# A change to a kernel

A Trainium2 kernel in raw Bass. Each change is traced through the code before it is run; then its result is given, and at the end why.

## The inputs

From the reference program:

~~~python
kernel_name = 'mk_prb_d1_jaxref_r8_d39e0a'
_drawn_inputs = setup_inputs
def setup_inputs(seed: int=0):
    np.random.seed(seed)
    _w = jnp.asarray
    def _L0_attn_setup():
        import jax, jax.numpy as jnp
        import numpy as np
        NUM_BUCKETS = 63
        def _rp_bucket(N):
            rel = jnp.arange(N)[None, :] - jnp.arange(N)[:, None]
            half = NUM_BUCKETS // 2
            return (jnp.clip(rel, -half, half) + half).astype(jnp.int32)
        key = jax.random.key(seed)
        ks = jax.random.split(key, 7)
        B, N, C, H = (4, 128, 128, 16)
        hd = C // H
        g = lambda k, shp, sc: jax.random.normal(k, shp, jnp.float32) * sc
        return {'x': g(ks[0], (B, N, C), 1.0), 'w_qkv': g(ks[1], (3 * C, C), C ** (-0.5)), 'w_proj': g(ks[2], (C, C), C ** (-0.5)), 'b_proj': jnp.zeros((C,), jnp.float32), 'rpe_q_table': g(ks[3], (H, hd, NUM_BUCKETS), 0.02), 'rpe_k_table': g(ks[4], (H, hd, NUM_BUCKETS), 0.02), 'rpe_v_table': g(ks[5], (H, NUM_BUCKETS, hd), 0.02)}
    _L0_attn_in = _L0_attn_setup()
    def _L0_ffn_setup():
        import jax, jax.numpy as jnp
        import numpy as np
        E = 64
        K = 6
        CAP = 64
        ROUTE_SCALE = 1.0
        key = jax.random.key(seed)
        ks = jax.random.split(key, 9)
        B, S, D, I = (2, 128, 128, 88)
        SI = 2 * I
        s = 0.02
        return {'x': jax.random.normal(ks[0], (B, S, D), jnp.float32), 'gate_w': jax.random.normal(ks[1], (E, D), jnp.float32) * s, 'gate_b': jnp.zeros((E,), jnp.float32), 'w1': jax.random.normal(ks[2], (E, I, D), jnp.float32) * s, 'w2': jax.random.normal(ks[3], (E, D, I), jnp.float32) * s, 'w3': jax.random.normal(ks[4], (E, I, D), jnp.float32) * s, 'ws1': jax.random.normal(ks[5], (SI, D), jnp.float32) * s, 'ws2': jax.random.normal(ks[6], (D, SI), jnp.float32) * s, 'ws3': jax.random.normal(ks[7], (SI, D), jnp.float32) * s}
    _L0_ffn_in = _L0_ffn_setup()
    _d = {'L0_attn_x': _L0_attn_in['x'], 'L0_attn_w_qkv': _L0_attn_in['w_qkv'], 'L0_attn_w_proj': _L0_attn_in['w_proj'], 'L0_attn_b_proj': _L0_attn_in['b_proj'], 'L0_attn_rpe_q_table': _L0_attn_in['rpe_q_table'], 'L0_attn_rpe_k_table': _L0_attn_in['rpe_k_table'], 'L0_attn_rpe_v_table': _L0_attn_in['rpe_v_table'], 'L0_ffn_gate_w': _L0_ffn_in['gate_w'], 'L0_ffn_gate_b': _L0_ffn_in['gate_b'], 'L0_ffn_w1': _L0_ffn_in['w1'], 'L0_ffn_w2': _L0_ffn_in['w2'], 'L0_ffn_w3': _L0_ffn_in['w3'], 'L0_ffn_ws1': _L0_ffn_in['ws1'], 'L0_ffn_ws2': _L0_ffn_in['ws2'], 'L0_ffn_ws3': _L0_ffn_in['ws3']}
    _x0 = _d['L0_attn_x']
    _d['L0_attn_x'] = jax.random.normal(jax.random.fold_in(jax.random.key(seed), 1), (4, 1024, 128), dtype=_x0.dtype)
    del _x0
    return _d
def setup_inputs(seed=0):
    import zlib
    import numpy as np
    out = dict(_drawn_inputs(seed))
    spreads = {'L0_attn_b_proj': (0.0, 0.367), 'L0_ffn_gate_b': (0.0, 0.8)}
    factors = {'L0_attn_rpe_q_table': 39.96,
     'L0_attn_rpe_k_table': 64.0,
     'L0_attn_rpe_v_table': 16.493,
     'L0_ffn_gate_w': 8.0,
     'L0_ffn_w1': 8.0,
     'L0_ffn_w2': 8.0,
     'L0_ffn_w3': 8.0,
     'L0_ffn_ws1': 8.0,
     'L0_ffn_ws2': 8.0,
     'L0_ffn_ws3': 8.0}
    for name, (base, spread) in spreads.items():
        noise = np.random.default_rng([zlib.crc32(name.encode()), seed]).standard_normal(out[name].shape)
        drawn = base * np.exp(spread * noise) if base else spread * noise
        out[name] = jnp.asarray(drawn.astype(out[name].dtype))
    for name, factor in factors.items():
        out[name] = (out[name] * factor).astype(out[name].dtype)
    return out
~~~

## The kernel

This version passes the check below. Parts that the changes do not touch are left out, as marked.

~~~python
from contextlib import ExitStack
import concourse.bass as bass
from concourse import mybir
F32 = mybir.dt.float32
BF16 = mybir.dt.bfloat16
I32 = mybir.dt.int32
ALU = mybir.AluOpType
ACT = mybir.ActivationFunctionType
AX = mybir.AxisListType
P = 128
COMBOS = 6
K_PART = [0, 0, 1, 1, 0, 2]
Q_PART = [0, 1, 0, 1, 2, 0]
TILE = 32
WIN = 3 * TILE
DIST = 4 * TILE - 1
ROW_M = 64
ROW_C = 67
ROW_K = 73
ROWS = 76
# ... lines 21 to 24 left out
def wait(eng, sem, value):
    if not isinstance(value, int) or value > 0:
        eng.wait_ge(sem, value)
# ... lines 28 to 33 left out
def value_kind(variant, s):
    if variant == 0:
        return 0
    if variant == 1:
# ... lines 38 to 45 stand in the diff
    G = T // 512
    H = 16
    HD = C // H
    HEADS = B * H
    NJ = N // P
    E = gate_b.shape[1]
    I = w1.shape[2]
    SC = float(HD) ** -0.5
    TOPK, CAP = 6, 64
# ... lines 55 to 57 left out
    with ctx:
        def sb(name, shape, dt=F32):
            return ctx.enter_context(nc.sbuf_tensor(name, shape, dt))
        def sem(name):
            return ctx.enter_context(nc.semaphore(name))
        def dram(name, shape, dt=F32):
            return nc.dram_tensor(name, shape, dt, kind="Internal").ap()
        q_stack = dram("q_stack", [H * HD, COMBOS, T], BF16)
# ... lines 66 to 72 stand in the diff
        dp_d = dram("dp_d", [DIST, DROW])
        xb_d = dram("xb_d", [E * CAP, C])
        yb_d = dram("yb_d", [E * CAP, C])
# ... lines 76 to 82 stand in the diff
        Qs = sb("Qs", [ROWS, 4, N], BF16)
        Ks = sb("Ks", [ROWS, 4, 2, N], BF16)
        Ksf = Ks[:, :, :, :].rearrange("p a b c -> p (a b c)")
        Qsf = Qs[:, :, :].rearrange("p a b -> p (a b)")
        tab = sb("tab", [ROWS, 4, 2, P], BF16)
        WT = sb("WT", [P, 4, NJ, WIN])
        Vst = sb("Vst", [P, 2, NJ, 8, 9])
        dq_e = sb("dq_e", [P, N])
        dq_s = sb("dq_s", [P, N])
        aj_e = sb("aj_e", [P, NJ, P])
        pa_s = sb("pa_s", [P, NJ, P])
        dp_e = sb("dp_e", [P, N])
        dp_s = sb("dp_s", [P, N])
# ... lines 96 to 99 left out
        ident = sb("ident", [P, P])
        zcol = sb("zcol", [P, 1])
# ... lines 102 to 104 left out
        yg = sb("yg", [P, TOPK, C])
# ... lines 106 to 108 left out
        ew2 = sb("ew2", [P, 2, 2 * C])
        exb = sb("exb", [P, 2, C])
        def cut(t, at, shape, dt=F32):
            n = 1
            for s in shape[1:]:
                n *= s
            w = n if dt == F32 else n // 2
            a = t[:, at:at + w]
            if dt != F32:
                a = a.bitcast(dt)
            names = " ".join("abcd"[:len(shape) - 1])
            kw = {"abcd"[k]: shape[k + 1] for k in range(len(shape) - 1)}
            return (a.rearrange(f"p ({names}) -> p {names}", **kw) if len(shape) > 2 else a), at + w
        at = 0
        LG, at = cut(PT, at, [P, NB, E])
        RB, at = cut(PT, at, [P, NB, E])
        RC, at = cut(PT, at, [P, NB, E])
        RD, at = cut(PT, at, [P, NB, E])
        ONf = ON[:, :, :].rearrange("p a b -> p (a b)")
        at = 0
        RV66, at = cut(ONf, at, [P, NB, E + 2])
        maskb, at = cut(ONf, at, [P, NB, E], BF16)
# ... lines 131 to 153 stand in the diff
        at = 0
        HG, at = cut(WTf, at, [P, 2, 512])
        wq_s, at = cut(WTf, at, [P, 3 * C + E])
        ws1_s, at = cut(WTf, at, [P, 2 * I])
        ws3_s, at = cut(WTf, at, [P, 2 * I])
        ws2_s, at = cut(WTf, at, [P, 2, C])
        bp_s, at = cut(WTf, at, [P, C])
        cqk, at = cut(WTf, at, [P, 2, 2 * H])
        st6, at = cut(WTf, at, [P, NB, 6])
        mean, at = cut(WTf, at, [P, NB])
# ... lines 164 to 189 stand in the diff
        xt_psum, xt_ready, qk_psum, qf_ready, kf_ready = (
            sem("xt_psum"), sem("xt_ready"), sem("qk_psum"), sem("qf_ready"), sem("kf_ready"))
        vg_psum, vg_copied = sem("vg_psum"), sem("vg_copied")
# ... lines 193 to 199 stand in the diff
            sem("route_max"), sem("route_exp"), sem("mask_ready"), sem("pos_psum"), sem("pos_read"),
            sem("idx_ready"), sem("wts_ready"))
        stack_in = [sem(f"stack_in{r}") for r in range(4)]
        wt_in = [sem(f"wt_in{r}") for r in range(4)]
        s1_ready, s1_read, s2_ready, s2_read = (
            sem("s1_ready"), sem("s1_read"), sem("s2_ready"), sem("s2_read"))
        accT_psum, mparts_ready, mrow_psum, mrow_ready = (
            sem("accT_psum"), sem("mparts_ready"), sem("mrow_psum"), sem("mrow_ready"))
        dq_psum, dq_copied, dq_out, dq_in = sem("dq_psum"), sem("dq_copied"), sem("dq_out"), sem("dq_in")
        aj_psum, aj_copied, aj_out = sem("aj_psum"), sem("aj_copied"), sem("aj_out")
        pa_out = [sem("pa_out0"), sem("pa_out1")]
        pa_in = sem("pa_in")
# ... lines 212 to 223 left out
        def iterations(eng, body):
# ... lines 225 to 229 left out
            yield
            with eng.Fori(HALF_LOOPS, LOOPS) as i:
                for r in range(4):
# ... lines 233 to 250 stand in the diff
            sp.dma_start(bp_s, b_proj.partition_broadcast(P)).then_inc(w_in, 16)
            sp.dma_start(gb_s, gate_b.partition_broadcast(P)).then_inc(w_in, 16)
# ... lines 253 to 264 stand in the diff
            sp.dma_start(dp_d[:, N:DROW], Z[0:DIST, 0:P]).then_inc(zeros_out, 16)
            sp.dma_start(pa_d.rearrange("(a p) n -> p a n", p=P), Z[:, :].rearrange("p (a n) -> p a n", n=P)).then_inc(zeros_out, 16)
            for n in range(E * CAP // 1024):
                sp.dma_start(xb_d[n * 1024:(n + 1) * 1024, :].rearrange("(p a) n -> p (a n)", p=P),
                             Z[:, :]).then_inc(zeros_out, 16)
            Zb = Z[0:H, :].bitcast(BF16)
# ... lines 271 to 298 stand in the diff
            def load_stacks(i, c):
                h, r = (4 * i + c) % HEADS, c % 4
                b, hh = batch_of(h), h % H
                tok = bass.ds(b * N, N)
                qs = q_stack.rearrange("(h d) n t -> h (d n) t", h=H)[bass.ds(hh, 1), :, tok].rearrange("a n t -> (a n) t")
                sp.dma_start(Qs[0:48, r, :], qs).then_inc(stack_in[r], 16)
                sp.dma_start(Qs[ROW_M:ROW_M + 9, r, :], q_far[bass.ds(hh, 1), :, tok].rearrange("a n t -> (a n) t")
                             ).then_inc(stack_in[r], 16)
                ks = k_stack.rearrange("(h d) n t -> h (d n) t", h=H)[bass.ds(hh, 1), :, tok].rearrange("a n t -> (a n) t")
                kf = k_far[bass.ds(hh, 1), :, tok].rearrange("a (v n) t -> n (a v) t", v=2)
                for v in range(2):
# ... lines 310 to 316 stand in the diff
            def window_out(c, i, part):
                h = 4 * i + c
                sp.wait_ge(s2_read, SLOTS * h + 8 * part + 8)
                wait(sp, pa_in, 16 * h)
                for s in range(4):
                    src = rows(PT[:, :], 0, PT[TILE * s:TILE * s + TILE, 0:1].ap)
                    base = PT[TILE * s:TILE * s + TILE, TILE * s + 4 * part * (N + P):TILE * s + 4 * part * (N + P) + WIN]
                    src = rows(base, base.offset, [list(base.ap[0]), [N + P, 4], [1, WIN]])
                    sp.dma_start(shear(s, 4 * part, 4 * part + 4, pa_d), src).then_inc(pa_out[part], 16)
# ... lines 326 to 383 left out
            sp.wait_ge(ex_out, 32 * (E // 2))
            for p in range(2):
                sp.wait_ge(ew_in[p], 64 * (E // 4 + 1))
            for _ in steps:
                pass
            sp.wait_ge(stack_in[0], 96 * (HEADS // 4 + 1))
            ov = out.rearrange("b (j p) c -> p (b j) c", p=P)
            with sp.Fori(0, G) as g:
                sp.wait_ge(pj_add, g + 1)
                sp.dma_start(ov[:, bass.ds(g * 4, 4), :], X[:, bass.ds(g * 4, 4), :]).then_inc(stored, 16)
# ... lines 394 to 461 stand in the diff
                for k in range(TOPK):
                    pool.indirect_dma_start(
                        out=xb_d, out_offset=bass.IndirectOffsetOnAxis(ap=idx[:, blk, k:k + 1], axis=0),
                        in_=XNA[:, blk, :], in_offset=None, bounds_check=E * CAP - 1, oob_is_err=False,
                    ).then_inc(scattered, 16)
            pool.wait_ge(ex_out, 32 * (E // 2))
            pool.memset(yg[:, :, :], 0.0).then_inc(y_added, 1)
            for blk in range(NB):
# ... lines 470 to 479 left out
                pool.wait_ge(gathered, 16 * TOPK * (blk + 1))
# ... lines 481 to 483 left out
                ystep(4, yg[:, 0, :], yg[:, 0, :], yg[:, 2, :], ALU.add)
                ystep(5, X[:, blk, :], X[:, blk, :], yg[:, 0, :], ALU.add)
        @block.tensor
# ... lines 487 to 529 stand in the diff
                mm(PS[:, m, :], trib, maskb[:, 8 * m:8 * m + 8, :].rearrange("p a e -> p (a e)"), stop=False)
                mm(PS[:, m, :], oneb, prevb[:, 8 * m:8 * m + 8, :].rearrange("p a e -> p (a e)"),
                   start=False).then_inc(pos_psum, 1)
# ... lines 533 to 690 left out
            with pe.Fori(0, G) as g:
# ... lines 692 to 697 left out
                for q in range(4):
                    ins = mm(PS[:, 1, q * P:(q + 1) * P], accm[:, 1, q * P:(q + 1) * P], wp[:, :], start=q == 0)
                ins.then_inc(pj_y, 1)
        @block.scalar
# ... lines 702 to 725 stand in the diff
            act.wait_ge(wts_ready, 1)
            act.wait_ge(pads_set, 1)
            def exps(i, c, u):
# ... lines 729 to 731 left out
                if half == 0:
                    wait(act, pv_done, NJ * (h - 1) + J + 1)
                    wait(act, pa_out[J // 4], 64 * h)
# ... lines 735 to 761 left out
            with act.Fori(0, E // 4) as k:
                for p in range(2):
# ... lines 764 to 767 left out
                    act.activation(dq_e[0:I, 256 + p * P:256 + p * P + P], PS[0:I, 7, 0:P], ACT.Exp, scale=-1.0).then_inc(ex_e, 1)
            for _ in steps:
                pass
            with act.Fori(0, G) as g:
                act.wait_ge(pj_T, g + 1)
                act.wait_ge(pj_y, g)
                act.activation(accm[:, 1, 0:512], PS[:, 0, :], ACT.Copy).then_inc(pj_Tc, 1)
        @block.vector
        def _(dve):
            n = [0]
            def step(ins):
# ... lines 779 to 785 stand in the diff
            for a in range(2):
                ins = dve.tensor_copy(TV[:, :, 4 * a:4 * a + 4, :].rearrange("p h v d -> p v h d"),
                                      PS[:, a, :].rearrange("p (v h d) -> p v h d", v=4, h=H))
            ins.then_inc(tv_ready, 1)
            dve.wait_ge(x_in, 64)
            with dve.Fori(0, NB) as k:
                dve.bn_stats(st6[:, bass.ds(k, 1), :].rearrange("p a s -> p (a s)"),
                             X[:, bass.ds(k, 1), :].rearrange("p a c -> p (a c)")).then_inc(bn_done, 1)
            dve.wait_ge(bn_done, NB)
# ... lines 795 to 801 left out
            step(dve.tensor_scalar(mean, mean, 0.5, None, ALU.mult))
            step(dve.tensor_scalar(rstd, rstd, 1e-5, None, ALU.add))
            dve.sem_inc(stats_ready, 1)
# ... lines 805 to 834 stand in the diff
                    src = PS[:, 3 + a, 0:384].rearrange("p (q n) -> p q n", q=2)
                    for q in range(2):
                        dve.tensor_copy(
                            VRf[:, bass.ds(g // 2, 1), bass.ds((g % 2) * 4 + 2 * a + q, 1), :, :].rearrange("p b j h d -> p (b j h) d"),
# ... lines 839 to 857 stand in the diff
            dve.wait_ge(vg_copied, G)
            step(dve.tensor_reduce(rmax, LG, AX.X, ALU.max))
            step(dve.tensor_tensor(RB, LG, over_e(rmax), ALU.subtract))
# ... lines 861 to 907 left out
            def iteration(i, c, peeled):
                h = 4 * i + c
                on = lambda m: (not peeled) or 0 <= c + m < HEADS
                for s in range(SLOTS):
                    if on(1):
                        dve.wait_ge(s1_ready, SLOTS * (h + 1) + s + 1)
                        dst = accm[:, (c + 1) % 2, 512 * (s % 2):512 * (s % 2) + 512]
# ... lines 915 to 933 left out
                    if s == 4 and on(0):
                        wait(dve, pv_done, NJ * (h - 1))
                        v = VR[:, bass.ds(batch_of(h), 1), bass.ds(h % H, 1), :, :].rearrange("p b h j d -> p (b h j) d")
                        t = TV[:, bass.ds(h % H, 1), :, :].rearrange("p h v d -> p (h v) d")
                        dve.tensor_tensor(Vst[:, c % 2, :, :, 0:HD], v.unsqueeze(2).broadcast_to([P, NJ, 8, HD]),
                                          t.unsqueeze(1).broadcast_to([P, NJ, 8, HD]), ALU.add).then_inc(v_ready, 1)
                    if s == 6 and on(-2):
                        hh = h - 2
                        dve.wait_ge(fin_psum, h - 1)
# ... lines 943 to 949 stand in the diff
                    if s == 9 and on(2):
                        dve.wait_ge(aj_psum, h + 3)
                        wait(dve, aj_out, 16 * (h + 2))
                        dve.tensor_copy(aj_e[:, :, :].rearrange("p a b -> p (a b)"), MISC).then_inc(aj_copied, 1)
                    if s == 12 and on(-1):
                        dve.wait_ge(dp_psum, h)
                        wait(dve, dp_out, 16 * (h - 1))
                        dve.tensor_copy(dp_e[:, :], MISC).then_inc(dp_copied, 1)
# ... lines 958 to 982 left out
            with dve.Fori(0, G) as g:
# ... lines 984 to 986 left out
                dve.tensor_tensor(X[:, bass.ds(g * 4, 4), :], X[:, bass.ds(g * 4, 4), :],
                                  PS[:, 1, :].rearrange("p (a c) -> p a c", a=4), ALU.add).then_inc(pj_add, 1)
def kernel(**inputs):
# ... lines 990 to 993 left out
    H, HD, NBK = a["attn_rpe_q_table"].shape
    C = H * HD
    E, D = a["ffn_gate_w"].shape
    I = a["ffn_w1"].shape[1]
# ... lines 998 to 1006 stand in the diff
            t[h, :, 0, h] = table[h, :, lower]
# ... lines 1008 to 1017 stand in the diff
            k = value_kind(v, s)
            if k is not None:
                vmask[k, v, TILE * s:TILE * s + TILE] = 1
# ... lines 1021 to 1025 left out
    arrays = {
        "x": a["attn_x"],
        "wqkvg": np.concatenate([wqkv.T, a["ffn_gate_w"].T], axis=1),
        "w_proj": a["attn_w_proj"].T,
# ... lines 1030 to 1037 stand in the diff
        "w1": a["ffn_w1"].transpose(2, 0, 1),
        "w3": a["ffn_w3"].transpose(2, 0, 1),
        "w2": a["ffn_w2"].transpose(2, 0, 1),
        "ws1": a["ffn_ws1"].T,
        "ws3": a["ffn_ws3"].T,
# ... lines 1043 to 1049 stand in the diff
    }
    nc = bacc.Bacc("TRN2", target_bir_lowering=False, num_devices=1)
    args, feed = [], {}
    for name, v in arrays.items():
        v = np.ascontiguousarray(v)
        feed[f"in_{name}"] = v
        args.append(nc.dram_tensor(f"in_{name}", v.shape, mybir.dt.from_np(v.dtype), kind="ExternalInput").ap())
# ... lines 1057 to 1060 left out
~~~

## The check

Each version is built for the chip and then run in the instruction-level simulator with its race detector on. The run must end, and the outputs must be finite and agree with the reference within bounds. A version can fail by a data race, a semaphore race, a deadlock, NaN or inf, wrong values, a read of memory that it has not written, or a refusal by the build. The simulator fills memory that was never written with NaN and refuses most reads of bytes that still belong to an earlier tile.

## Change 1, to the kernel above

~~~diff
--- before.py
+++ after.py
@@ -38,8 +38,8 @@
         return 1
     r = {2: -1, 3: 4}.get(variant, variant - 4)
     return None if abs(s - r) <= 1 else (0 if s < r else 1)
-def program(nc, x, wqkvg, w_proj, b_proj, rk_far, rq_far, rk_rows, rq_rows, rv_rows, rv_far,
-            gate_b, w1, w3, w2, ws1, ws3, ws2, ident_c, tri_c, part_c, kconst_c, vmask_c, slot_c, out):
+def program(nc, x, wqkvg, w_proj, b_proj, rk_far, rq_far, rk_dist, rq_dist, rv_rows, rv_far,
+            gate_b, w1, w3, w2, ws1, ws3, ws2, ident_c, tri_c, kconst_c, vmask_c, slot_c, out):
     B, N, C = x.shape
     T = B * N
     NB = T // P
@@ -66,7 +66,7 @@
         k_stack = dram("k_stack", [H * HD, COMBOS, T], BF16)
         q_far = dram("q_far", [H, 9, T], BF16)
         k_far = dram("k_far", [H, 6, T], BF16)
-        tab_stack = dram("tab_stack", [48, H, 2, P], BF16)
+        tab_stack = dram("tab_stack", [H * HD, COMBOS, 2, P], BF16)
         dq_d = dram("dq_d", [DIST, DROW])
         aj_d = dram("aj_d", [N, P])
         pa_d = dram("pa_d", [N, P])
@@ -76,7 +76,7 @@
         X = sb("X", [P, NB, C])
         XNA = sb("XNA", [P, NB, C])
         VR = sb("VR", [P, B, H, NJ, HD])
-        ON = sb("ON", [P, NB, C])
+        ON = sb("ON", [P, max(NB, 32), C])
         TV = sb("TV", [P, H, 8, HD])
         PT = sb("PT", [P, TILE + NJ * N + TILE])
         accm = sb("accm", [P, 2, N])
@@ -131,23 +131,24 @@
         assert at <= NB * C
         accf = accm[:, :, :].rearrange("p a b -> p (a b)")
         prevb, at = cut(accf, 0, [P, NB, E], BF16)
-        at = 0
-        XN, at = cut(accf, at, [P, 4, C])
-        XT, at = cut(accf, at, [P, 512])
+        pas = pa_s[:, :, :].rearrange("p a b -> p (a b)")
+        XN, at = cut(accf, 0, [P, 4, C])
+        XT, at = cut(accf, at, [P, 2, 512])
         QF, at = cut(accf, at, [P, 512])
-        KF, at = cut(accf, at, [P, 512])
-        at = 0
-        CF, at = cut(dq_e, at, [P, 512])
-        QR, at = cut(dq_e, at, [P, 512])
-        at = 0
-        KR, at = cut(dp_e, at, [P, 512])
-        CR, at = cut(dp_e, at, [P, 512])
-        at = 0
-        QP, at = cut(dq_s, at, [P, 3, 512], BF16)
-        at = 0
-        KP, at = cut(dp_s, at, [P, 3, 512], BF16)
-        pas = pa_s[:, :, :].rearrange("p a b -> p (a b)")
-        CP, at = cut(pas, 0, [P, 3, 512], BF16)
+        CF, QR = dq_e[:, 0:512], dq_e[:, 512:N]
+        KR, CR = dp_e[:, 0:512], dp_e[:, 512:N]
+        QP = [cut(dq_s, 0, [P, 3, 512], BF16)[0]]
+        KP = [cut(dp_s, 0, [P, 3, 512], BF16)[0]]
+        CP = [cut(pas, 0, [P, 3, 512], BF16)[0]]
+        fz = 0
+        QP1, fz = cut(ONf, fz, [P, 3, 512], BF16)
+        KP1, fz = cut(ONf, fz, [P, 3, 512], BF16)
+        CP1, fz = cut(ONf, fz, [P, 3, 512], BF16)
+        QP.append(QP1)
+        KP.append(KP1)
+        CP.append(CP1)
+        KF, fz = cut(ONf, fz, [P, 512])
+        Z, fz = cut(ONf, fz, [P, 1024])
         aje = aj_e[:, :, :].rearrange("p a b -> p (a b)")
         EX, at = cut(aje, 0, [P, 2, 512])
         WTf = WT[:, :, :, :].rearrange("p a b c -> p (a b c)")
@@ -164,26 +165,28 @@
         rstd, at = cut(WTf, at, [P, NB])
         tmpn, at = cut(WTf, at, [P, 2, NB])
         assert at <= 3072
-        Vf = Vst[:, :, :, :, :].rearrange("p a b c d -> p (a b c d)")
+        ygf = yg[:, :, :].rearrange("p a b -> p (a b)")
         at = 0
-        gb_s, at = cut(Vf, at, [P, E])
-        slot_s, at = cut(Vf, at, [P, E])
-        trib, at = cut(Vf, at, [P, P], BF16)
-        oneb, at = cut(Vf, at, [P, P], BF16)
-        rmax, at = cut(Vf, at, [P, NB])
-        rsum, at = cut(Vf, at, [P, NB])
-        top8, at = cut(Vf, at, [P, NB, 8])
-        assert at <= 1152
+        gb_s, at = cut(ygf, at, [P, E])
+        slot_s, at = cut(ygf, at, [P, E])
+        trib, at = cut(ygf, at, [P, P], BF16)
+        oneb, at = cut(ygf, at, [P, P], BF16)
+        rmax, at = cut(ygf, at, [P, NB])
+        rsum, at = cut(ygf, at, [P, NB])
+        top8, at = cut(ygf, at, [P, NB, 8])
+        assert at <= TOPK * C
         vm_s = dp_s[0:2, 0:8 * P]
         ewf = ew[:, :, :].rearrange("p a b -> p (a b)")
         rvf_s = ewf[0:2, 0:C]
-        part_s = sb("part_s", [48, 2, 3])
+        tres = exb
+        tprt, _ = cut(ew2[:, :, :].rearrange("p a b -> p (a b)"), 0, [P, 3, 2, P], BF16)
         PS = ctx.enter_context(nc.psum_tensor("PS", [P, 8, 512], F32))
         MISC = PS[:, 6:8, :].rearrange("p a b -> p (a b)")
         w_in, x_in, c_in, tabs_in = sem("w_in"), sem("x_in"), sem("c_in"), sem("tabs_in")
-        zero_set, one_set, zeros_out = sem("zero_set"), sem("one_set"), sem("zeros_out")
+        zero_set, one_set, zeros_out, zcol_set, k_zeroed = (
+            sem("zero_set"), sem("one_set"), sem("zeros_out"), sem("zcol_set"), sem("k_zeroed"))
         psum_zeroed, pads_set, kconst_in = sem("psum_zeroed"), sem("pads_set"), sem("kconst_in")
-        dve_step, pool_step, cut_step = sem("dve_step"), sem("pool_step"), sem("cut_step")
+        dve_step, cut_step, tab_step = sem("dve_step"), sem("cut_step"), sem("tab_step")
         bn_done, max_step, rden_ready = sem("bn_done"), sem("max_step"), sem("rden_ready")
         stats_ready, rstd_ready = sem("stats_ready"), sem("rstd_ready")
         xn_ready, xna_copied = sem("xn_ready"), sem("xna_copied")
@@ -193,7 +196,7 @@
         sh_psum, sh_exp, sh_ready, z_psum, z_added = (
             sem("sh_psum"), sem("sh_exp"), sem("sh_ready"), sem("z_psum"), sem("z_added"))
         c_psum, cf_ready, cqk_scaled = sem("c_psum"), sem("cf_ready"), sem("cqk_scaled")
-        q_cut, k_cut, c_cut, stacks_out = sem("q_cut"), sem("k_cut"), sem("c_cut"), sem("stacks_out")
+        q_cut, k_cut, c_cut, stacks_out = sem("q_cut"), sem("k_cut"), sem("c_cut"), [sem("stacks_out0"), sem("stacks_out1")]
         tv_psum, tv_ready, tabs_cut, tabs_out = (
             sem("tv_psum"), sem("tv_ready"), sem("tabs_cut"), sem("tabs_out"))
         route_max, route_exp, mask_ready, pos_psum, pos_read, idx_ready, wts_ready = (
@@ -233,18 +236,42 @@
                     body(i, 2 + r, False)
             for h in range(HEADS - 2, HEADS + 2):
                 body(0, h, True)
+        def groups(eng, body):
+            for g in range(2):
+                body(g, g % 2, 0)
+            with eng.Fori(1, max(1, G // 2 - 1)) as k:
+                for p in range(2):
+                    body(2 * k + p, p, k)
+            for g in range(max(2, G - 2), G):
+                body(g, g % 2, g // 2)
+        def after(g, n=1):
+            return not isinstance(g, int) or g + n < G
         def batch_of(h):
             b = h // H
             return b if isinstance(h, int) else nc.s_assert_within(
                 b, 0, B - 1, skip_runtime_bounds_check_because="the loops' heads are below HEADS")
         def rows(t, offset, pattern):
             return bass.AP(t.tensor, offset, pattern)
+        STORES = 16 * (3 + 3 + 4)
         ZEROS = 16 * (5 + E * CAP // 1024 + 3 * (T // 1024))
         block = ctx.enter_context(nc.Block())
         @block.sync
         def _(sp):
+            def parts_out(dst, src, part, sem_):
+                for n in range(0, COMBOS, 2):
+                    a, b = part[n], part[n + 1]
+                    s = src[:, a:a + 1, :].ap
+                    view = bass.AP(src.tensor, src[:, a:a + 1, :].offset,
+                                   [list(s[0]), [(b - a) * src.ap[1][0], 2], list(s[-1])])
+                    sp.dma_start(dst[:, n:n + 2, :], view).then_inc(sem_, 16)
+            xv = x.rearrange("b (j p) c -> p (b j) c", p=P)
+            for g in range(4):
+                n = NB // 4
+                sp.dma_start(X[:, n * g:n * g + n, :], xv[:, n * g:n * g + n, :]).then_inc(x_in, 16)
+            for dst, src in ((tres[:, 0, :], rk_dist), (tres[:, 1, :], rq_dist), (ident[:, :], ident_c)):
+                sp.dma_start(dst, src).then_inc(tabs_in, 16)
             for dst, src in ((wq_s, wqkvg), (ws1_s, ws1), (ws3_s, ws3), (wp[:, :], w_proj),
-                             (ident[:, :], ident_c), (cqk[:, 0, :], rk_far), (cqk[:, 1, :], rq_far)):
+                             (cqk[:, 0, :], rk_far), (cqk[:, 1, :], rq_far)):
                 sp.dma_start(dst, src).then_inc(w_in, 16)
             sp.dma_start(ws2_s[0:I], ws2.rearrange("c i d -> i c d")).then_inc(w_in, 16)
             sp.dma_start(RV[0:DIST, :, :], rv_rows).then_inc(w_in, 16)
@@ -253,12 +280,10 @@
             sp.dma_start(slot_s, slot_c.partition_broadcast(P)).then_inc(w_in, 16)
             sp.dma_start(vm_s, vmask_c).then_inc(w_in, 16)
             sp.dma_start(rvf_s, rv_far).then_inc(w_in, 16)
-            xv = x.rearrange("b (j p) c -> p (b j) c", p=P)
-            for g in range(4):
-                n = NB // 4
-                sp.dma_start(X[:, n * g:n * g + n, :], xv[:, n * g:n * g + n, :]).then_inc(x_in, 16)
+            sp.wait_ge(tabs_cut, 1)
+            parts_out(tab_stack[:, :, 0, :], tprt[:, :, 0, :], K_PART, tabs_out)
+            parts_out(tab_stack[:, :, 1, :], tprt[:, :, 1, :], Q_PART, tabs_out)
             sp.wait_ge(zero_set, 1)
-            Z = dp_e
             sp.dma_start(dq_d[:, 0:N], Z[0:DIST, :]).then_inc(zeros_out, 16)
             sp.dma_start(dq_d[:, N:DROW], Z[0:DIST, 0:P]).then_inc(zeros_out, 16)
             sp.dma_start(dp_d[:, 0:N], Z[0:DIST, :]).then_inc(zeros_out, 16)
@@ -271,28 +296,21 @@
             for n in range(3):
                 for m in range(T // 1024):
                     sp.dma_start(q_far[:, n, m * 1024:(m + 1) * 1024], Zb[:, 0:1024]).then_inc(zeros_out, 16)
-            sp.wait_ge(zeros_out, ZEROS)
-            with sp.Fori(0, G) as g:
+            def stores(g, p, k2):
                 tok = bass.ds(g * 512, 512)
                 sp.wait_ge(q_cut, g + 1)
-                for n, part in enumerate(Q_PART):
-                    sp.dma_start(q_stack[:, n, tok], QP[:, part, :]).then_inc(stacks_out, 16)
+                parts_out(q_stack[:, :, tok], QP[p], Q_PART, stacks_out[p])
                 sp.wait_ge(k_cut, g + 1)
-                for n, part in enumerate(K_PART):
-                    sp.dma_start(k_stack[:, n, tok], KP[:, part, :]).then_inc(stacks_out, 16)
+                parts_out(k_stack[:, :, tok], KP[p], K_PART, stacks_out[p])
                 sp.wait_ge(c_cut, g + 1)
-                for n in range(3):
-                    for m in range(2):
-                        sp.dma_start(q_far[:, 3 + 3 * m + n, tok],
-                                     CP[16 * m:16 * m + 16, n, :]).then_inc(stacks_out, 16)
-                        sp.dma_start(k_far[:, 3 * m + n, tok],
-                                     CP[32 + 16 * m:48 + 16 * m, n, :]).then_inc(stacks_out, 16)
-            sp.wait_ge(stacks_out, 24 * 16 * G)
-            sp.wait_ge(tabs_cut, 2)
-            for n, t in ((0, Ksf), (1, Qsf)):
-                sp.dma_start(tab_stack[:, :, n, :],
-                             t[0:48, 0:H * P].rearrange("p (h n) -> p h n", h=H)).then_inc(tabs_out, 16)
-            sp.wait_ge(tabs_out, 32)
+                for m in range(2):
+                    sp.dma_start(q_far[:, 3 + 3 * m:6 + 3 * m, tok], CP[p][16 * m:16 * m + 16, :, :]).then_inc(stacks_out[p], 16)
+                    sp.dma_start(k_far[:, 3 * m:3 * m + 3, tok], CP[p][32 + 16 * m:48 + 16 * m, :, :]).then_inc(stacks_out[p], 16)
+            groups(sp, stores)
+            sp.wait_ge(zeros_out, ZEROS)
+            for p in range(2):
+                sp.wait_ge(stacks_out[p], STORES * (G // 2))
+            sp.wait_ge(tabs_out, 96)
             sp.wait_ge(pads_set, 1)
             sp.wait_ge(kconst_in, 64)
             sp.wait_ge(wts_ready, 1)
@@ -310,7 +328,8 @@
                     sp.dma_start(Ks[0:48, r, v, :], ks).then_inc(stack_in[r], 16)
                 sp.dma_start(Ks[ROW_K:ROWS, r, :, :], kf).then_inc(stack_in[r], 16)
                 sp.dma_start(tab[0:48, r, :, :],
-                             tab_stack[:, bass.ds(hh, 1), :, :].rearrange("p a v n -> p (a v) n")).then_inc(stack_in[r], 16)
+                             tab_stack.rearrange("(h d) n v p -> h (d n) v p", h=H)[bass.ds(hh, 1), :, :, :].rearrange(
+                                 "a n v p -> (a n) v p")).then_inc(stack_in[r], 16)
             def shear(s, J0, J1, t):
                 return rows(t, (P * J0 + TILE * s) * P + TILE - 1,
                             [[P - 1, TILE], [P * P, J1 - J0], [1, WIN]])
@@ -394,68 +413,38 @@
             sp.wait_ge(stored, 16 * G)
         @block.gpsimd
         def _(pool):
-            n = [0]
-            def step(ins):
-                n[0] += 1
-                ins.then_inc(pool_step, 1)
-                pool.wait_ge(pool_step, n[0])
-            pool.memset(dp_e[:, :], 0.0).then_inc(zero_set, 1)
+            pool.memset(Z, 0.0).then_inc(zero_set, 1)
             pool.dma_start(trib, tri_c).then_inc(c_in, 16)
-            pool.dma_start(part_s[:, :, :], part_c).then_inc(c_in, 16)
             pool.memset(oneb, 1.0).then_inc(one_set, 1)
-            pool.wait_ge(c_in, 32)
-            pool.wait_ge(zeros_out, ZEROS)
-            zero_row = zcol[:, :].broadcast_to([P, 512])
-            step(pool.memset(zcol[:, :], 0.0))
-            with pool.Fori(0, G) as g:
-                pool.wait_ge(xn_ready, g + 1)
-                pool.tensor_copy(XNA[:, bass.ds(g * 4, 4), :], XN).then_inc(xna_copied, 1)
-                for m, (F, R, Pt, rdy, done, np_) in enumerate(
-                        ((KF, KR, KP, kf_ready, k_cut, P), (CF, CR, CP, cf_ready, c_cut, 64))):
-                    def gstep(ins, k):
-                        ins.then_inc(cut_step, 1)
-                        pool.wait_ge(cut_step, g * 8 + (4 * m + k))
-                    pool.wait_ge(rdy, g + 1)
-                    pool.wait_ge(stacks_out, 24 * 16 * g)
-                    gstep(pool.tensor_tensor(Pt[0:np_, 0, :], F[0:np_, :], zero_row[0:np_, :], ALU.add), 1)
-                    gstep(pool.tensor_tensor(R[0:np_, :], F[0:np_, :], Pt[0:np_, 0, :], ALU.subtract), 2)
-                    gstep(pool.tensor_tensor(Pt[0:np_, 1, :], R[0:np_, :], zero_row[0:np_, :], ALU.add), 3)
-                    gstep(pool.tensor_tensor(R[0:np_, :], R[0:np_, :], Pt[0:np_, 1, :], ALU.subtract), 4)
-                    pool.tensor_tensor(Pt[0:np_, 2, :], R[0:np_, :], zero_row[0:np_, :], ALU.add).then_inc(done, 1)
-            res = Ksf[0:48, 4 * N:8 * N].bitcast(F32)
-            prt = Ksf[0:48, 2 * N:4 * N]
-            mul = Qsf[0:48, 2 * N:4 * N]
-            for m, (src, dst) in enumerate(((rk_rows, Ksf), (rq_rows, Qsf))):
-                part = dst[0:48, 0:H * P]
-                pool.dma_start(res, src).then_inc(tabs_in, 16)
-                pool.wait_ge(tabs_in, 16 * (m + 1))
-                if m == 1:
-                    step(pool.tensor_scalar(res, res, SC, None, ALU.mult))
-                step(pool.tensor_copy(prt, res))
-                step(pool.tensor_tensor(res, res, prt, ALU.subtract))
-                step(pool.tensor_scalar(part, prt, part_s[:, m, 0:1], None, ALU.mult))
-                for k in (1, 2):
-                    step(pool.tensor_copy(prt, res))
-                    if k == 1:
-                        step(pool.tensor_tensor(res, res, prt, ALU.subtract))
-                    step(pool.tensor_scalar(mul, prt, part_s[:, m, k:k + 1], None, ALU.mult))
-                    ins = pool.tensor_tensor(part, part, mul, ALU.add)
-                    if k == 1:
-                        step(ins)
-                ins.then_inc(tabs_cut, 1)
-                pool.wait_ge(tabs_cut, m + 1)
-            pool.wait_ge(tabs_out, 32)
-            pool.wait_ge(wts_ready, 1)
+            pool.memset(Ks[:, :, :, :], 0.0).then_inc(k_zeroed, 1)
+            pool.wait_ge(k_zeroed, 1)
+            for r in range(4):
+                pool.dma_start(Ks[ROW_M:ROW_K, r, :, :], kconst_c).then_inc(kconst_in, 16)
             pool.memset(Qs[:, :, :], 1.0)
             pool.memset(tab[:, :, :, :], 0.0)
             for J in range(2):
                 pool.memset(Vst[:, J, :, :, :], 1.0)
+            pool.memset(zcol[:, :], 0.0).then_inc(zcol_set, 1)
+            pool.wait_ge(zcol_set, 1)
+            zero_row = zcol[:, :].broadcast_to([P, 512])
+            pool.wait_ge(c_in, 16)
+            def group(g, p, k2):
+                pool.wait_ge(xn_ready, g + 1)
+                pool.tensor_copy(XNA[:, bass.ds(g * 4, 4), :], XN).then_inc(xna_copied, 1)
+                for m, (F, R, Pt, rdy, done, np_) in enumerate(
+                        ((KF, KR, KP[p], kf_ready, k_cut, P), (CF, CR, CP[p], cf_ready, c_cut, 64))):
+                    def gstep(ins, k):
+                        ins.then_inc(cut_step, 1)
+                        pool.wait_ge(cut_step, g * 6 + (3 * m + k))
+                    pool.wait_ge(rdy, g + 1)
+                    gstep(pool.tensor_tensor(R[0:np_, :], F[0:np_, :], Pt[0:np_, 0, :], ALU.subtract), 1)
+                    gstep(pool.tensor_tensor(Pt[0:np_, 1, :], R[0:np_, :], zero_row[0:np_, :], ALU.add), 2)
+                    gstep(pool.tensor_tensor(R[0:np_, :], R[0:np_, :], Pt[0:np_, 1, :], ALU.subtract), 3)
+                    pool.tensor_tensor(Pt[0:np_, 2, :], R[0:np_, :], zero_row[0:np_, :], ALU.add).then_inc(done, 1)
+            groups(pool, group)
+            pool.wait_ge(wts_ready, 1)
             pool.memset(PT[:, 0:TILE], 0.0)
-            pool.memset(PT[:, TILE + NJ * N:], 0.0)
-            pool.memset(Ks[:, :, :, :], 0.0).then_inc(pads_set, 1)
-            pool.wait_ge(pads_set, 1)
-            for r in range(4):
-                pool.dma_start(Ks[ROW_M:ROW_K, r, :, :], kconst_c).then_inc(kconst_in, 16)
+            pool.memset(PT[:, TILE + NJ * N:], 0.0).then_inc(pads_set, 1)
             pool.wait_ge(idx_ready, 1)
             pool.wait_ge(xna_copied, G)
             for blk in range(NB):
@@ -487,43 +476,53 @@
         def _(pe):
             def mm(o, l, r, start=True, stop=True):
                 return pe.matmul(o, l, r, start=start, stop=stop, skip_group_check=True)
-            pe.wait_ge(w_in, 16 * 14)
+            pe.wait_ge(w_in, 16 * 13)
+            pe.wait_ge(tabs_in, 48)
             for v in range(8):
                 ins = mm(PS[:, v // 4, (v % 4) * P:(v % 4 + 1) * P], vm_s[:, v * P:(v + 1) * P], rvf_s,
                          start=v % 4 == 0)
             ins.then_inc(tv_psum, 1)
             pe.wait_ge(tv_ready, 1)
             pe.wait_ge(cqk_scaled, 1)
-            with pe.Fori(0, G) as g:
+            def transposes(g):
                 pe.wait_ge(xn_ready, g + 1)
-                pe.wait_ge(z_added, g)
+                wait(pe, z_added, g - 1)
                 for q in range(4):
                     ins = pe.transpose(PS[:, 0, q * P:(q + 1) * P], XN[:, q, :], ident[:, :])
                 ins.then_inc(xt_psum, 1)
-                pe.wait_ge(xt_ready, g + 1)
-                pe.wait_ge(cf_ready, g)
-                mm(PS[:, 1, :], wq_s[:, 0:C], XT).then_inc(qk_psum, 1)
-                pe.wait_ge(sh_ready, 2 * g)
-                mm(PS[:, 2, :], wq_s[:, C:2 * C], XT).then_inc(qk_psum, 1)
-                pe.wait_ge(vg_copied, g)
-                for q in range(4):
-                    ins = mm(PS[:, 3 + q // 2, (q % 2) * 192:(q % 2) * 192 + 192], XT[:, q * P:(q + 1) * P],
-                             wq_s[:, 2 * C:3 * C + E], start=q % 2 == 0)
-                ins.then_inc(vg_psum, 1)
-                mm(PS[0:I, 5, :], ws1_s[:, 0:I], XT)
-                mm(PS[0:I, 6, :], ws3_s[:, 0:I], XT).then_inc(sh_psum, 1)
-                mm(PS[0:I, 7, :], ws1_s[:, I:2 * I], XT)
-                pe.wait_ge(kf_ready, g + 1)
-                mm(PS[0:I, 2, :], ws3_s[:, I:2 * I], XT).then_inc(sh_psum, 1)
-                pe.wait_ge(qf_ready, g + 1)
-                mm(PS[0:32, 1, :], cqk[:, 0, :], QF)
-                mm(PS[32:64, 1, :], cqk[:, 1, :], KF).then_inc(c_psum, 1)
+            def shared_out(g):
                 pe.wait_ge(sh_ready, 2 * g + 2)
                 for q in range(4):
                     for a in range(2):
                         ins = mm(PS[:, 0, q * P:(q + 1) * P], HG[0:I, a, q * P:(q + 1) * P], ws2_s[0:I, a, :],
                                  start=q == 0 and a == 0, stop=a == 1)
                 ins.then_inc(z_psum, 1)
+            def group(g, p, k2):
+                XTp = XT[:, p, :]
+                pe.wait_ge(xt_ready, g + 1)
+                wait(pe, cf_ready, g)
+                mm(PS[:, 1, :], wq_s[:, 0:C], XTp).then_inc(qk_psum, 1)
+                wait(pe, vg_copied, g)
+                for q in range(4):
+                    ins = mm(PS[:, 3 + q // 2, (q % 2) * 192:(q % 2) * 192 + 192], XT[:, p, q * P:(q + 1) * P],
+                             wq_s[:, 2 * C:3 * C + E], start=q % 2 == 0)
+                ins.then_inc(vg_psum, 1)
+                if not isinstance(g, int) or g > 0:
+                    shared_out(g - 1)
+                mm(PS[:, 2, :], wq_s[:, C:2 * C], XTp).then_inc(qk_psum, 1)
+                mm(PS[0:I, 5, :], ws1_s[:, 0:I], XTp)
+                mm(PS[0:I, 6, :], ws3_s[:, 0:I], XTp).then_inc(sh_psum, 1)
+                mm(PS[0:I, 7, :], ws1_s[:, I:2 * I], XTp)
+                pe.wait_ge(kf_ready, g + 1)
+                mm(PS[0:I, 2, :], ws3_s[:, I:2 * I], XTp).then_inc(sh_psum, 1)
+                if after(g):
+                    transposes(g + 1)
+                pe.wait_ge(qf_ready, g + 1)
+                mm(PS[0:32, 1, :], cqk[:, 0, :], QF)
+                mm(PS[32:64, 1, :], cqk[:, 1, :], KF).then_inc(c_psum, 1)
+            transposes(0)
+            groups(pe, group)
+            shared_out(G - 1)
             pe.wait_ge(mask_ready, 1)
             pe.wait_ge(z_added, G)
             for m in range(NB // 8):
@@ -702,24 +701,33 @@
         def _(act):
             act.wait_ge(stats_ready, 1)
             act.activation(rstd, rstd, ACT.Sqrt).then_inc(rstd_ready, 1)
-            with act.Fori(0, G) as g:
+            def columns(g, p):
                 act.wait_ge(xt_psum, g + 1)
-                act.wait_ge(sh_psum, 2 * g)
-                act.activation(XT, PS[:, 0, :], ACT.Copy).then_inc(xt_ready, 1)
+                wait(act, sh_psum, 2 * g - 2)
+                act.activation(XT[:, p, :], PS[:, 0, :], ACT.Copy).then_inc(xt_ready, 1)
+            def group(g, p, k2):
                 act.wait_ge(qk_psum, 2 * g + 1)
-                act.wait_ge(q_cut, g)
-                act.wait_ge(c_psum, g)
-                act.activation(QF, PS[:, 1, :], ACT.Copy, scale=SC).then_inc(qf_ready, 1)
+                wait(act, stacks_out[p], STORES * k2)
+                wait(act, q_cut, g)
+                wait(act, c_psum, g)
+                act.activation(QF, PS[:, 1, :], ACT.Copy, scale=SC)
+                act.activation(QP[p][:, 0, :], PS[:, 1, :], ACT.Copy, scale=SC).then_inc(qf_ready, 1)
                 act.wait_ge(qk_psum, 2 * g + 2)
-                act.wait_ge(k_cut, g)
-                act.activation(KF, PS[:, 2, :], ACT.Copy).then_inc(kf_ready, 1)
-                act.wait_ge(sh_ready, 2 * g)
+                wait(act, k_cut, g)
+                act.activation(KF, PS[:, 2, :], ACT.Copy)
+                act.activation(KP[p][:, 0, :], PS[:, 2, :], ACT.Copy).then_inc(kf_ready, 1)
+                wait(act, sh_ready, 2 * g)
                 for a in range(2):
                     act.wait_ge(sh_psum, 2 * g + a + 1)
                     act.activation(EX[0:I, a, :], PS[0:I, 5 + 2 * a, :], ACT.Exp, scale=-1.0).then_inc(sh_exp, 1)
+                if after(g):
+                    columns(g + 1, 1 - p)
                 act.wait_ge(c_psum, g + 1)
-                act.wait_ge(c_cut, g)
-                act.activation(CF[0:64, :], PS[0:64, 1, :], ACT.Copy).then_inc(cf_ready, 1)
+                wait(act, c_cut, g)
+                act.activation(CF[0:64, :], PS[0:64, 1, :], ACT.Copy)
+                act.activation(CP[p][0:64, 0, :], PS[0:64, 1, :], ACT.Copy).then_inc(cf_ready, 1)
+            columns(0, 0)
+            groups(act, group)
             act.wait_ge(route_max, 1)
             act.activation(RB[:, :, :].rearrange("p a e -> p (a e)"), RB[:, :, :].rearrange("p a e -> p (a e)"),
                            ACT.Exp).then_inc(route_exp, 1)
@@ -779,7 +787,13 @@
                 n[0] += 1
                 ins.then_inc(dve_step, 1)
                 dve.wait_ge(dve_step, n[0])
-            dve.wait_ge(w_in, 16 * 14)
+            dve.wait_ge(tabs_in, 48)
+            step(dve.tensor_scalar(tres[:, 1, :], tres[:, 1, :], SC, None, ALU.mult))
+            for k in range(2):
+                step(dve.tensor_copy(tprt[:, k, :, :], tres[:, :, :]))
+                step(dve.tensor_tensor(tres[:, :, :], tres[:, :, :], tprt[:, k, :, :], ALU.subtract))
+            dve.tensor_copy(tprt[:, 2, :, :], tres[:, :, :]).then_inc(tabs_cut, 1)
+            dve.wait_ge(w_in, 16 * 13)
             dve.tensor_copy(identb[:, :], ident[:, :])
             dve.tensor_scalar(cqk[:, 1, :], cqk[:, 1, :], SC, None, ALU.mult).then_inc(cqk_scaled, 1)
             dve.wait_ge(tv_psum, 1)
@@ -805,30 +819,35 @@
             dve.wait_ge(rstd_ready, 1)
             step(dve.reciprocal(rstd, rstd))
             base = n[0]
-            PER = 10
-            with dve.Fori(0, G) as g:
+            def rows_of(g):
+                wait(dve, xt_psum, g)
+                wait(dve, xna_copied, g)
+                for q in range(4):
+                    ins = dve.tensor_scalar(XN[:, q, :], X[:, bass.ds(g * 4 + q, 1), :].rearrange("p a c -> p (a c)"),
+                                            mean[:, bass.ds(g * 4 + q, 1)], rstd[:, bass.ds(g * 4 + q, 1)],
+                                            ALU.subtract, ALU.mult)
+                ins.then_inc(xn_ready, 1)
+            def shared_add(g):
+                dve.wait_ge(z_psum, g + 1)
+                dve.tensor_tensor(X[:, bass.ds(g * 4, 4), :], X[:, bass.ds(g * 4, 4), :],
+                                  PS[:, 0, :].rearrange("p (q c) -> p q c", q=4), ALU.add).then_inc(z_added, 1)
+            PER = 9
+            def group(g, p, k2):
                 k = [0]
                 def gstep(ins):
                     k[0] += 1
                     ins.then_inc(dve_step, 1)
                     dve.wait_ge(dve_step, g * PER + (base + k[0]))
-                dve.wait_ge(xt_psum, g)
-                dve.wait_ge(xna_copied, g)
-                for q in range(4):
-                    ins = dve.tensor_scalar(XN[:, q, :], X[:, bass.ds(g * 4 + q, 1), :].rearrange("p a c -> p (a c)"),
-                                            mean[:, bass.ds(g * 4 + q, 1)], rstd[:, bass.ds(g * 4 + q, 1)],
-                                            ALU.subtract, ALU.mult)
-                ins.then_inc(xn_ready, 1)
+                if after(g):
+                    rows_of(g + 1)
                 dve.wait_ge(xn_ready, g + 1)
                 dve.tensor_tensor(X[:, bass.ds(g * 4, 4), :], X[:, bass.ds(g * 4, 4), :],
                                   bp_s[:, :].unsqueeze(1).broadcast_to([P, 4, C]), ALU.add)
                 dve.wait_ge(qf_ready, g + 1)
-                dve.wait_ge(stacks_out, 24 * 16 * g)
-                gstep(dve.tensor_copy(QP[:, 0, :], QF))
-                gstep(dve.tensor_tensor(QR, QF, QP[:, 0, :], ALU.subtract))
-                gstep(dve.tensor_copy(QP[:, 1, :], QR))
-                gstep(dve.tensor_tensor(QR, QR, QP[:, 1, :], ALU.subtract))
-                dve.tensor_copy(QP[:, 2, :], QR).then_inc(q_cut, 1)
+                gstep(dve.tensor_tensor(QR, QF, QP[p][:, 0, :], ALU.subtract))
+                gstep(dve.tensor_copy(QP[p][:, 1, :], QR))
+                gstep(dve.tensor_tensor(QR, QR, QP[p][:, 1, :], ALU.subtract))
+                dve.tensor_copy(QP[p][:, 2, :], QR).then_inc(q_cut, 1)
                 dve.wait_ge(vg_psum, g + 1)
                 VRf = VR[:, :, :, :, :].rearrange("p b h j d -> p b j h d")
                 for a in range(2):
@@ -839,19 +858,22 @@
                             src[:, q, 0:C].rearrange("p (h d) -> p h d", h=H))
                     ins = dve.tensor_copy(LG[:, bass.ds(g * 4 + 2 * a, 2), :], src[:, :, C:C + E])
                 ins.then_inc(vg_copied, 1)
+                if not isinstance(g, int) or g > 0:
+                    shared_add(g - 1)
                 for a in range(2):
                     dve.wait_ge(sh_exp, 2 * g + a + 1)
                     gstep(dve.tensor_scalar(EX[0:I, a, :], EX[0:I, a, :], 1.0, None, ALU.add))
                     gstep(dve.reciprocal(EX[0:I, a, :], EX[0:I, a, :]))
-                    if a == 0:
-                        dve.wait_ge(z_psum, g)
                     gstep(dve.tensor_tensor(EX[0:I, a, :], PS[0:I, 5 + 2 * a, :], EX[0:I, a, :], ALU.mult))
                     dve.tensor_tensor(HG[0:I, a, :], PS[0:I, 6 if a == 0 else 2, :], EX[0:I, a, :], ALU.mult).then_inc(sh_ready, 1)
-                dve.wait_ge(z_psum, g + 1)
-                dve.tensor_tensor(X[:, bass.ds(g * 4, 4), :], X[:, bass.ds(g * 4, 4), :],
-                                  PS[:, 0, :].rearrange("p (q c) -> p q c", q=4), ALU.add).then_inc(z_added, 1)
-            assert k[0] == PER
+                assert k[0] == PER
+            rows_of(0)
+            groups(dve, group)
+            shared_add(G - 1)
             n[0] = base + PER * G
+            dve.wait_ge(zeros_out, ZEROS)
+            for p in range(2):
+                dve.wait_ge(stacks_out[p], STORES * (G // 2))
             def over_e(a):
                 return a.unsqueeze(2).broadcast_to([P, NB, E])
             dve.wait_ge(z_added, G)
@@ -943,7 +965,7 @@
                         o = MISC[:, 0:128].rearrange("p (a b) -> p a b", a=NJ)
                         dve.reciprocal(rden[:, :], o[:, :, HD]).then_inc(rden_ready, 1)
                         dve.wait_ge(rden_ready, h - 1)
-                        dst = ON[:, :, :].rearrange("p (b j) (h d) -> p b h j d", b=B, h=H)[
+                        dst = ON[:, 0:NB, :].rearrange("p (b j) (h d) -> p b h j d", b=B, h=H)[
                             :, bass.ds(batch_of(hh), 1), bass.ds(hh % H, 1), :, :].rearrange("p b h j d -> p (b h j) d")
                         dve.tensor_tensor(dst, o[:, :, 0:HD], rden[:, :].unsqueeze(2).broadcast_to([P, NJ, HD]),
                                           ALU.mult).then_inc(on_ready, 1)
@@ -998,9 +1020,8 @@
     f32 = np.float32
     def by_distance(table, sign):
         return table[..., np.clip(sign * (np.arange(P) - (DIST // 2)), -31, 31) + 31]
-    def stack_rows(table, sign):
-        t = by_distance(table, sign).transpose(1, 0, 2)
-        return np.repeat(t, COMBOS, axis=0).reshape(COMBOS * HD, H * P)
+    def rows_by_distance(table, sign):
+        return by_distance(table, sign).reshape(C, P)
     def far(table, lower, upper):
         t = np.zeros((H, HD, 2, H), f32)
         for h in range(H):
@@ -1008,10 +1029,6 @@
             t[h, :, 1, h] = table[h, :, upper]
         return t.reshape(C, 2 * H)
     wqkv = a["attn_w_qkv"]
-    part = np.zeros((COMBOS * HD, 2, 3), f32)
-    for r in range(COMBOS * HD):
-        part[r, 0, K_PART[r % COMBOS]] = 1
-        part[r, 1, Q_PART[r % COMBOS]] = 1
     vmask = np.zeros((2, 8, P), f32)
     for v in range(8):
         for s in range(4):
@@ -1030,8 +1047,8 @@
         "b_proj": a["attn_b_proj"].reshape(1, C),
         "rk_far": far(a["attn_rpe_k_table"], 0, NBK - 1),
         "rq_far": far(a["attn_rpe_q_table"], NBK - 1, 0),
-        "rk_rows": stack_rows(a["attn_rpe_k_table"], -1),
-        "rq_rows": stack_rows(a["attn_rpe_q_table"], 1),
+        "rk_dist": rows_by_distance(a["attn_rpe_k_table"], -1),
+        "rq_dist": rows_by_distance(a["attn_rpe_q_table"], 1),
         "rv_rows": by_distance(a["attn_rpe_v_table"].transpose(0, 2, 1), -1).transpose(2, 0, 1)[:DIST],
         "rv_far": np.stack([a["attn_rpe_v_table"][:, 0].reshape(C), a["attn_rpe_v_table"][:, NBK - 1].reshape(C)]),
         "gate_b": a["ffn_gate_b"].reshape(1, E),
@@ -1043,7 +1060,6 @@
         "ws2": a["ffn_ws2"].T.reshape(2, I, D),
         "ident_c": np.eye(P, dtype=f32),
         "tri_c": np.triu(np.ones((P, P), f32), 1),
-        "part_c": part,
         "kconst_c": kc,
         "vmask_c": vmask.reshape(2, 8 * P),
         "slot_c": (np.arange(E) * 64 + 1).astype(f32).reshape(1, E),
~~~

### Trace

1. Hunks in order.
   - Signature: `rk_dist`/`rq_dist` replace the row tables and `part_c` goes.
   - `tab_stack` becomes `[H * HD, COMBOS, 2, P]`. `ON` takes `max(NB, 32)` rows.
   - Aliases: `XT` gets two slots in `accf`. `QP`, `KP`, `CP` get a second copy in `ONf`, along with `KF` and `Z`.
   - Routing scratch moves from `Vst` to `yg`. `tres` is `exb` and `tprt` lies in `ew2`.
   - Semaphores: `stacks_out` splits in two; `zcol_set`, `k_zeroed` and `tab_step` are new.
   - `groups` peels g = 0, 1, 6, 7 and loops over g = 2..5.
   - SP: loads reordered, `parts_out` added, waits moved. Pool: memsets moved early, table cutting removed, cutting reduced to 3 steps.
   - PE, ACT, DVE: software pipeline over banks 0 to 7. DVE cuts the tables and later waits for `zeros_out` and `stacks_out`.
   - Host arrays follow.

2. Sizes. NB=32, G=8, so `ONf` has 4096 words. Cuts: 3×768 + 512 + 1024 = 3840. `accf`: 512 + 1024 + 512 = 2048, exactly its size. `yg` has 768 words: 64×4 + 32 + 32 + 256 = 576. `tprt` takes 384 of `ew2`'s 512. `tres` is [128,2,128], all of `exb`. `ON` does not grow and `part_s` disappears, so SBUF does not rise.

3. Load counts. `w_in`: 6 in the loop, then ws2, RV, bp, gb, slot, vm, rvf = 13, matching `16 * 13`. `tabs_in` has 3, wait 48. `x_in` has 4, wait 64. `tabs_out` gets 3+3 DMAs, wait 96. `ZEROS` = 16×(5+4+12), and the transfers are unchanged. `c_in` now has one DMA, wait 16. All are full counts, so no partial completion can meet them.

4. Table values. DVE scales `tres[:, 1, :]` by SC, then copies, subtracts, copies, subtracts, copies, with a `step` between each dependent pair. `parts_out` uses K_PART for v=0 and Q_PART for v=1. The read side `(h d) n v p -> h (d n) v p` gives row d*6+n, the old `np.repeat` order. `by_distance(...).reshape(C, P)` gives row h*8+d. The values agree.

5. Is `parts_out` legal? K pairs (0,0), (1,1), (0,2) have steps 0, 0, +2 parts; Q pairs (0,1), (0,1), (2,0) have +1, +1, −2. The last starts at part 2 and goes back to part 0, inside the tile. Partitions stay in dim 0, and the DMA page permits repeated source elements. Nothing in the Trainium skill says whether a DMA may step backwards. The AP is rebuilt from `src.tensor` after a bitcast, so bf16 must travel with that handle; the printed lines do not show it. Both remain small risks at build.

6. Store buffers. Each group posts 3+3+4 = 10 DMAs, 160 on `stacks_out[p]`. ACT waits `STORES * k2`: none for g=0,1; 160 for g=2,3; 480 for g=6,7. Group g's own stores cannot start before ACT fills part 0, so the count cannot be met early. DVE writes Q parts 1 and 2 only after `qf_ready`, Pool its parts after `kf_ready`/`cf_ready`; all follow that ACT wait. The final wait is 640 on each, 4 groups of 160.

7. PE bank 0. `transposes(g+1)` waits `z_added` ≥ g, meaning `shared_add(g-1)` has read it. `shared_out(g-1)` follows `xt_ready` ≥ g+1, so `columns(g)` has read it. At the end `shared_out(7)` could meet `shared_add(6)`: it waits `sh_ready` 16, and DVE issues those products after `shared_add(6)`, whose result precedes later completed `gstep`s. Ordered.

8. Bank 1: the q matmul waits `cf_ready` g and the c matmuls wait `qf_ready` g+1. Each is raised by the second of two ACT copies on a FIFO engine. Bank 2: the k matmul follows `shared_out(g-1)`, hence `sh_ready` 2g, so DVE has read the old ws3 product; its reuse waits `kf_ready` g+1. Banks 5, 6, 7 are covered by the same `sh_ready` 2g; at g=0 there is no predecessor. Banks 3 and 4 wait `vg_copied` g.

9. `XT`: `columns(g+1, 1-p)` waits `sh_psum` 2g, raised by group g−1's last matmul on that slot. `XN`: `rows_of(g+1)` waits `xt_psum` and `xna_copied` g+1. `QF` waits `q_cut` g and `c_psum` g; `KF` adds `k_cut` g. `CF` waits `c_cut` g. `HG` is rewritten after `shared_add(g-1)` waited `z_psum` g, and `EX` after `sh_ready` 2g.

10. Deadlock, middle trip g=3. DVE `rows_of(4)` needs `xt_psum` 4, from PE group 2, and `xna_copied` 4, Pool's first act of group 3. Pool reaches it after `cf_ready` 3, from ACT group 2. PE's q matmul needs `cf_ready` 3 too. `shared_out(2)` needs `sh_ready` 6, from DVE group 2. `transposes(4)` needs `xn_ready` 5 (DVE, start of group 3) and `z_added` 3, from `shared_add(2)`, which needs only `z_psum` 3, issued earlier. ACT `columns(4)` precedes its c copy, while PE transposes before the c matmuls, so the orders agree. First trip: `transposes(0)` needs only `rows_of(0)`. Last: `after(7)` is false on all engines. No cycle.

11. Step counts. DVE: 3 q steps + 2×3 = 9 = `PER`, and `n[0] = base + PER * G`. Pool: `g * 6 + (3 * m + k)` reaches 6 per group. `cut_step` and `dve_step` stay exact.

12. Removed waits. Pool no longer waits for `zeros_out` before scattering into `xb_d`; DVE waits `zeros_out` before routing, and Pool waits `idx_ready`, which follows. `Z` no longer overlaps `KR`, so early cutting is harmless. Zeroed `q_far` rows 0–2 are disjoint from stored rows 3–8. `RV66` and `maskb` overlap `QP1`, `KF` and `Z`, and DVE's waits for `zeros_out` and both `stacks_out` precede routing. `prevb` overlaps `XN`; `c_cut` behind `stacks_out` follows Pool's last `XNA` copy. `vm_s` overlaps `KP[0]`; PE reads it before any `qk_psum`.

13. Early memsets. `Ks` is zeroed, `k_zeroed` waited, then the constants are loaded. `Qs` and `Vst` no longer host scratch. SP loads stacks after `pads_set`, `kconst_in` 64 and `stacks_out`. PT's pads still follow `wts_ready`, since `LG` lies there. `yg` is cleared only after `ex_out`. Uses of `exb` and `ew2` in left-out lines cannot be checked; the printed expert waits come later.

14. Weighing. No ordering, count or value fault was found. The riskiest new access is the reuse of `ON` for `KF`, `Z` and the second cut buffers, closed by DVE's `dve.wait_ge(stacks_out[p], STORES * (G // 2))` and its `zeros_out` wait. The residual risk is the build accepting the hand-made views of step 5 and what left-out lines do with moved buffers. The forecast is a pass.

Verdict before the run: it passes the check (chance of passing: 77 in 100).

### Result

The version passed the check.

## Why change 1 passed

A near version failed with a semaphore race:

~~~text
SemaphoreRace: Activation (I-9854) waits for semaphore $140 stacks_out >= 160, which can be met by SP (I-102) (incremented it to 16), SP (I-103) (incremented it to 32), SP (I-104) (incremented it to 48), SP (I-106) (incremented it to 64), SP (I-107) (incremented it to 80), SP (I-108) (incremented it to 96), SP (I-110) (incremented it to 112), SP (I-111) (incremented it to 128), SP (I-112) (incremented it to 144), SP (I-113) (incremented it to 160) and also by SP (I-110) (incremented it to 112), SP (I-111) (incremented it to 128), SP (I-112) (incremented it to 144), SP (I-113) (incremented it to 160), SP (I-130) (incremented it to 176), SP (I-135) (incremented it to 192), SP (I-140) (incremen [cut]
~~~

From that version to this one (the hunks that bear on the fault; 4 others are left out):

~~~diff
--- before.py
+++ after.py
@@ -197,5 +197,5 @@
             sem("sh_psum"), sem("sh_exp"), sem("sh_ready"), sem("z_psum"), sem("z_added"))
         c_psum, cf_ready, cqk_scaled = sem("c_psum"), sem("cf_ready"), sem("cqk_scaled")
-        q_cut, k_cut, c_cut, stacks_out = sem("q_cut"), sem("k_cut"), sem("c_cut"), sem("stacks_out")
+        q_cut, k_cut, c_cut, stacks_out = sem("q_cut"), sem("k_cut"), sem("c_cut"), [sem("stacks_out0"), sem("stacks_out1")]
         tv_psum, tv_ready, tabs_cut, tabs_out = (
             sem("tv_psum"), sem("tv_ready"), sem("tabs_cut"), sem("tabs_out"))
@@ -238,10 +238,11 @@
                 body(0, h, True)
         def groups(eng, body):
-            body(0, 0)
-            if G > 2:
-                with eng.Fori(0, (G - 2) // 2) as k:
-                    body(2 * k + 1, 1)
-                    body(2 * k + 2, 0)
-            body(G - 1, 1)
+            for g in range(2):
+                body(g, g % 2, 0)
+            with eng.Fori(1, max(1, G // 2 - 1)) as k:
+                for p in range(2):
+                    body(2 * k + p, p, k)
+            for g in range(max(2, G - 2), G):
+                body(g, g % 2, g // 2)
         def after(g, n=1):
             return not isinstance(g, int) or g + n < G
@@ -296,17 +297,18 @@
                 for m in range(T // 1024):
                     sp.dma_start(q_far[:, n, m * 1024:(m + 1) * 1024], Zb[:, 0:1024]).then_inc(zeros_out, 16)
-            def stores(g, p):
+            def stores(g, p, k2):
                 tok = bass.ds(g * 512, 512)
                 sp.wait_ge(q_cut, g + 1)
-                parts_out(q_stack[:, :, tok], QP[p], Q_PART, stacks_out)
+                parts_out(q_stack[:, :, tok], QP[p], Q_PART, stacks_out[p])
                 sp.wait_ge(k_cut, g + 1)
-                parts_out(k_stack[:, :, tok], KP[p], K_PART, stacks_out)
+                parts_out(k_stack[:, :, tok], KP[p], K_PART, stacks_out[p])
                 sp.wait_ge(c_cut, g + 1)
                 for m in range(2):
-                    sp.dma_start(q_far[:, 3 + 3 * m:6 + 3 * m, tok], CP[p][16 * m:16 * m + 16, :, :]).then_inc(stacks_out, 16)
-                    sp.dma_start(k_far[:, 3 * m:3 * m + 3, tok], CP[p][32 + 16 * m:48 + 16 * m, :, :]).then_inc(stacks_out, 16)
+                    sp.dma_start(q_far[:, 3 + 3 * m:6 + 3 * m, tok], CP[p][16 * m:16 * m + 16, :, :]).then_inc(stacks_out[p], 16)
+                    sp.dma_start(k_far[:, 3 * m:3 * m + 3, tok], CP[p][32 + 16 * m:48 + 16 * m, :, :]).then_inc(stacks_out[p], 16)
             groups(sp, stores)
             sp.wait_ge(zeros_out, ZEROS)
-            sp.wait_ge(stacks_out, STORES * G)
+            for p in range(2):
+                sp.wait_ge(stacks_out[p], STORES * (G // 2))
             sp.wait_ge(tabs_out, 96)
             sp.wait_ge(pads_set, 1)
@@ -704,7 +706,7 @@
                 wait(act, sh_psum, 2 * g - 2)
                 act.activation(XT[:, p, :], PS[:, 0, :], ACT.Copy).then_inc(xt_ready, 1)
-            def group(g, p):
+            def group(g, p, k2):
                 act.wait_ge(qk_psum, 2 * g + 1)
-                wait(act, stacks_out, STORES * (g - 1))
+                wait(act, stacks_out[p], STORES * k2)
                 wait(act, q_cut, g)
                 wait(act, c_psum, g)
@@ -871,5 +873,6 @@
             n[0] = base + PER * G
             dve.wait_ge(zeros_out, ZEROS)
-            dve.wait_ge(stacks_out, STORES * G)
+            for p in range(2):
+                dve.wait_ge(stacks_out[p], STORES * (G // 2))
             def over_e(a):
                 return a.unsqueeze(2).broadcast_to([P, NB, E])
~~~

The easiest place to break was slot reuse in the doubled `QP`, `KP`, `CP`. Before group g refills slot p, ACT must know that group g-2's ten stores have finished reading it, while group g-1's stores on the other slot may still be in flight.

The near version counted both slots on one semaphore: `wait(act, stacks_out, STORES * (g - 1))`, which is 160 at g = 2. The message lists one set of ten SP increments that meets it, and another that has I-110 to I-113 but continues with I-130, I-135, I-140. Group 0 posts only ten stores, which end at 160, so the increments to 176 and beyond belong to later stores, group 1's first. They could fill the count while some of group 0's stores still read slot 0. The message states the race. The DMA page gives the rule: completion is not FIFO per issuing engine, so DMAs in flight together need one semaphore per slot.

Here `wait(act, stacks_out[p], STORES * k2)` counts one slot only. `groups` was rearranged so that k2 is g // 2: 160 for g = 2, 3; 320 for g = 4, 5; 480 for g = 6, 7. Group g's own stores wait for `q_cut` g + 1, which follows ACT's fill, so exactly 16 × 10 × k2 increments can exist on that semaphore at the wait. SP and DVE end on 640 for each slot, four groups of 160.

The trace in hindsight. The forecast was right. Step 6 decided it: it counted ten stores per group on `stacks_out[p]` and showed that group g's own stores cannot fill the wait. Step 14 then ranked the `ON` overlay as riskiest, though the near failure lay in the slot wait.

Step 10 is false twice. "needs only `z_psum` 3": `shared_add(2)` also stands behind DVE's waits for `qf_ready` 4 and `vg_psum` 4, both fed by matmuls PE issues before `transposes(4)`. "`transposes(0)` needs only `rows_of(0)`": PE first waits for `tv_ready` and `cqk_scaled`. Neither creates a cycle.

The pass settles step 5's doubt for build and simulator: the rebuilt views, the backward step included, were accepted. On a chip they are not run. Step 13 left the uses of `exb` and `ew2` to left-out lines.

To carry over. When a DMA-drained buffer becomes two slots, check that each refill waits on a semaphore only that slot's stores increment, with the trip count of that slot; a shared total can be met by the other slot's stores, unless their increments are ordered after the wait or after the increments it counts, in which case sharing is safe.
